# Quarter-offset table filled on the vector engine with its own semaphore, and one more wait ahead of the token transpose in the expert block

A Trainium2 kernel in raw Bass, reviewed for correctness before it was run.

## The reference

~~~python
import numpy as np
import jax
import jax.numpy as jnp
def _softmax(x, axis=-1):
    return jax.nn.softmax(x, axis=axis)
def _gelu(x):
    return jax.nn.gelu(x, approximate=True)
def _silu(x):
    return jax.nn.silu(x)
def _sigmoid(x):
    return jax.nn.sigmoid(x)
def _layernorm(x, axis=-1, eps=1e-05):
    m = jnp.mean(x, axis=axis, keepdims=True)
    v = jnp.var(x, axis=axis, keepdims=True)
    return (x - m) / jnp.sqrt(v + eps)
def _scatter_add(tgt, idx, src, axis=0):
    return tgt.at[idx].add(src)
def _segment_sum(src, seg, n):
    return jax.ops.segment_sum(src, seg, n)
kernel_name = 'mk_flamingo_gated_d1_seqx_r2_fcca64'
def setup_inputs(seed: int=0):
    np.random.seed(seed)
    _w = jnp.asarray
    def _rec_inputs():
        import jax
        import jax.numpy as jnp
        _rk = jax.random.key(seed)
        x = -0.0002928 + 1 * jax.random.normal(jax.random.fold_in(_rk, 1), (8, 512, 1024), jnp.float32)
        _lenS = 512 - jax.random.randint(jax.random.fold_in(_rk, 7), (8,), 0, max(1, 512 // 4) + 1, jnp.int32)
        _lenS2 = 512 - jax.random.randint(jax.random.fold_in(_rk, 8), (8,), 0, max(1, 512 // 4) + 1, jnp.int32)
        _ctx_2048P = jax.random.normal(jax.random.fold_in(_rk, 11), (8, 16, 1024), jnp.float32)
        _ctx_2048c = jax.random.dirichlet(jax.random.fold_in(_rk, 511), 0.3 * jnp.ones((16,), jnp.float32), (8, 512))
        _ctx_2048t = jnp.einsum('bsk,bkd->bsd', _ctx_2048c, _ctx_2048P)
        _ctx_2048t = _ctx_2048t * jax.lax.rsqrt(jnp.mean(jnp.square(_ctx_2048t)) + 1e-12) * 0.953939
        ctx_2048 = -1.39393e-06 + 0.999914 * (_ctx_2048t + 0.3 * jax.random.normal(jax.random.fold_in(_rk, 611), (8, 512, 1024), jnp.float32))
        _g = jax.random.normal(jax.random.fold_in(_rk, 9001), (2, 1), jnp.float32)
        _g = jnp.sign(_g) * jnp.maximum(jnp.abs(_g), 1.0) + (_g == 0) * 1.0
        g_xattn = _g[0]
        g_ffn = _g[1]
        return (x, ctx_2048, g_xattn, g_ffn)
    x, ctx_2048, g_xattn, g_ffn = _rec_inputs()
    def _L0_xattn_setup():
        import jax, jax.numpy as jnp
        import numpy as np
        B, S, E, NH = (2, 512, 1024, 16)
        DH = E // NH
        EPS = 1e-06
        def _mlstm_forward(q, k, v, Wi, bi, Wf, bf, ln_scale):
            b, s, e = q.shape
            nh = Wi.shape[1]
            dh = e // nh
            x = jnp.concatenate([q, k, v], axis=-1)
            ig = (x @ Wi + bi).transpose(0, 2, 1)[..., None]
            fg = (x @ Wf + bf).transpose(0, 2, 1)[..., None]
            split = lambda t: t.reshape(b, s, nh, dh).transpose(0, 2, 1, 3)
            qh, kh, vh = (split(q), split(k), split(v))
            log_f = jax.nn.log_sigmoid(fg)
            log_f_cum = jnp.concatenate([jnp.zeros((b, nh, 1, 1), q.dtype), jnp.cumsum(log_f, axis=2)], axis=2)
            fg_mat = log_f_cum - jnp.transpose(log_f_cum, (0, 1, 3, 2))
            ltr = jnp.tril(jnp.ones((s, s), dtype=bool))
            log_fg = jnp.where(ltr, fg_mat[:, :, 1:, 1:], -jnp.inf)
            log_D = log_fg + jnp.transpose(ig, (0, 1, 3, 2))
            max_log_D = jnp.max(log_D, axis=-1, keepdims=True)
            D = jnp.exp(log_D - max_log_D)
            qk = jnp.einsum('bhsd,bhtd->bhst', qh, kh) / jnp.sqrt(jnp.asarray(dh, q.dtype))
            C = qk * D
            normalizer = jnp.maximum(jnp.abs(C.sum(-1, keepdims=True)), jnp.exp(-max_log_D))
            Cn = C / (normalizer + EPS)
            h = jnp.einsum('bhst,bhtd->bhsd', Cn, vh)
            mu = h.mean(-1, keepdims=True)
            var = ((h - mu) ** 2).mean(-1, keepdims=True)
            hn = (h - mu) * jax.lax.rsqrt(var + EPS)
            hn = hn * ln_scale.reshape(1, nh, 1, dh)
            return hn.transpose(0, 2, 1, 3).reshape(b, s, e)
        key = jax.random.key(seed)
        ks = jax.random.split(key, 6)
        q = jax.random.normal(ks[0], (B, S, E), dtype=jnp.float32)
        k = jax.random.normal(ks[1], (B, S, E), dtype=jnp.float32)
        v = jax.random.normal(ks[2], (B, S, E), dtype=jnp.float32)
        Wi = jax.random.normal(ks[3], (3 * E, NH), dtype=jnp.float32) * 0.02
        bi = jax.random.normal(ks[4], (NH,), dtype=jnp.float32) * 0.1
        Wf = jax.random.normal(ks[5], (3 * E, NH), dtype=jnp.float32) * 0.02
        bf = jnp.linspace(3.0, 6.0, NH, dtype=jnp.float32)
        ln_scale = jnp.ones((E,), dtype=jnp.float32)
        return {'q': q, 'k': k, 'v': v, 'Wi': Wi, 'bi': bi, 'Wf': Wf, 'bf': bf, 'ln_scale': ln_scale}
    _L0_xattn_all = _L0_xattn_setup()
    _L0_xattn_in = {k: v for k, v in _L0_xattn_all.items() if k in ('Wi', 'bi', 'Wf', 'bf', 'ln_scale')}
    del _L0_xattn_all
    def _L0_ffn_setup():
        import jax, jax.numpy as jnp
        import numpy as np
        B, S, D = (2, 1024, 1024)
        E, TOP_K = (16, 2)
        F_EXP, F_SH = (512, 1024)
        def _reference_tuple_inner(hidden_states, router_w, gate_w, up_w, down_w, shared_gate_w, shared_up_w, shared_down_w):
            b, s, d = hidden_states.shape
            flat = hidden_states.reshape(-1, d)
            T = flat.shape[0]
            router_logits = flat @ router_w.T
            probs = jax.nn.softmax(router_logits, axis=-1)
            topk_w, topk_idx = jax.lax.top_k(probs, TOP_K)
            topk_w = topk_w / jnp.sum(topk_w, axis=-1, keepdims=True)
            shared = jax.nn.silu(flat @ shared_gate_w) * (flat @ shared_up_w) @ shared_down_w
            flat_idx = topk_idx.reshape(-1)
            flat_w = topk_w.reshape(-1)
            token_ids = jnp.repeat(jnp.arange(T), TOP_K)
            order = jnp.argsort(flat_idx)
            sorted_tok = token_ids[order]
            sorted_w = flat_w[order]
            group_sizes = jnp.bincount(flat_idx, length=E).astype(jnp.int32)
            xs = flat[sorted_tok]
            g = jax.lax.ragged_dot(xs, gate_w, group_sizes)
            u = jax.lax.ragged_dot(xs, up_w, group_sizes)
            h = jax.nn.silu(g) * u
            dn = jax.lax.ragged_dot(h, down_w, group_sizes)
            routed = jnp.zeros_like(flat).at[sorted_tok].add(sorted_w[:, None] * dn)
            output = (shared + routed).reshape(b, s, d)
            return (output, router_logits)
        key = jax.random.key(seed)
        ks = jax.random.split(key, 8)
        scale = 0.02
        return {'hidden_states': jax.random.normal(ks[0], (B, S, D), jnp.float32), 'router_w': jax.random.normal(ks[1], (E, D), jnp.float32) * scale, 'gate_w': jax.random.normal(ks[2], (E, D, F_EXP), jnp.float32) * scale, 'up_w': jax.random.normal(ks[3], (E, D, F_EXP), jnp.float32) * scale, 'down_w': jax.random.normal(ks[4], (E, F_EXP, D), jnp.float32) * scale, 'shared_gate_w': jax.random.normal(ks[5], (D, F_SH), jnp.float32) * scale, 'shared_up_w': jax.random.normal(ks[6], (D, F_SH), jnp.float32) * scale, 'shared_down_w': jax.random.normal(ks[7], (F_SH, D), jnp.float32) * scale}
    _L0_ffn_all = _L0_ffn_setup()
    _L0_ffn_in = {k: v for k, v in _L0_ffn_all.items() if k in ('router_w', 'gate_w', 'up_w', 'down_w', 'shared_gate_w', 'shared_up_w', 'shared_down_w')}
    del _L0_ffn_all
    return {'x': x, 'ctx_2048': ctx_2048, 'g_xattn': g_xattn, 'g_ffn': g_ffn, 'L0_xattn_Wi': _L0_xattn_in['Wi'], 'L0_xattn_bi': _L0_xattn_in['bi'], 'L0_xattn_Wf': _L0_xattn_in['Wf'], 'L0_xattn_bf': _L0_xattn_in['bf'], 'L0_xattn_ln_scale': _L0_xattn_in['ln_scale'], 'L0_ffn_router_w': _L0_ffn_in['router_w'], 'L0_ffn_gate_w': _L0_ffn_in['gate_w'], 'L0_ffn_up_w': _L0_ffn_in['up_w'], 'L0_ffn_down_w': _L0_ffn_in['down_w'], 'L0_ffn_shared_gate_w': _L0_ffn_in['shared_gate_w'], 'L0_ffn_shared_up_w': _L0_ffn_in['shared_up_w'], 'L0_ffn_shared_down_w': _L0_ffn_in['shared_down_w']}
def reference(x, ctx_2048, g_xattn, g_ffn, L0_xattn_Wi, L0_xattn_bi, L0_xattn_Wf, L0_xattn_bf, L0_xattn_ln_scale, L0_ffn_router_w, L0_ffn_gate_w, L0_ffn_up_w, L0_ffn_down_w, L0_ffn_shared_gate_w, L0_ffn_shared_up_w, L0_ffn_shared_down_w):
    import jax
    import jax.numpy as jnp
    def _L0_xattn_ref(q, k, v, Wi, bi, Wf, bf, ln_scale):
        import jax, jax.numpy as jnp
        import numpy as np
        B, S, E, NH = (2, 512, 1024, 16)
        DH = E // NH
        EPS = 1e-06
        def _mlstm_forward(q, k, v, Wi, bi, Wf, bf, ln_scale):
            b, s, e = q.shape
            nh = Wi.shape[1]
            dh = e // nh
            x = jnp.concatenate([q, k, v], axis=-1)
            ig = (x @ Wi + bi).transpose(0, 2, 1)[..., None]
            fg = (x @ Wf + bf).transpose(0, 2, 1)[..., None]
            split = lambda t: t.reshape(b, s, nh, dh).transpose(0, 2, 1, 3)
            qh, kh, vh = (split(q), split(k), split(v))
            log_f = jax.nn.log_sigmoid(fg)
            log_f_cum = jnp.concatenate([jnp.zeros((b, nh, 1, 1), q.dtype), jnp.cumsum(log_f, axis=2)], axis=2)
            fg_mat = log_f_cum - jnp.transpose(log_f_cum, (0, 1, 3, 2))
            ltr = jnp.tril(jnp.ones((s, s), dtype=bool))
            log_fg = jnp.where(ltr, fg_mat[:, :, 1:, 1:], -jnp.inf)
            log_D = log_fg + jnp.transpose(ig, (0, 1, 3, 2))
            max_log_D = jnp.max(log_D, axis=-1, keepdims=True)
            D = jnp.exp(log_D - max_log_D)
            qk = jnp.einsum('bhsd,bhtd->bhst', qh, kh) / jnp.sqrt(jnp.asarray(dh, q.dtype))
            C = qk * D
            normalizer = jnp.maximum(jnp.abs(C.sum(-1, keepdims=True)), jnp.exp(-max_log_D))
            Cn = C / (normalizer + EPS)
            h = jnp.einsum('bhst,bhtd->bhsd', Cn, vh)
            mu = h.mean(-1, keepdims=True)
            var = ((h - mu) ** 2).mean(-1, keepdims=True)
            hn = (h - mu) * jax.lax.rsqrt(var + EPS)
            hn = hn * ln_scale.reshape(1, nh, 1, dh)
            return hn.transpose(0, 2, 1, 3).reshape(b, s, e)
        return _mlstm_forward(q, k, v, Wi, bi, Wf, bf, ln_scale)
    def _L0_ffn_ref(hidden_states, router_w, gate_w, up_w, down_w, shared_gate_w, shared_up_w, shared_down_w):
        import jax, jax.numpy as jnp
        import numpy as np
        B, S, D = (2, 1024, 1024)
        E, TOP_K = (16, 2)
        F_EXP, F_SH = (512, 1024)
        def _reference_tuple_inner(hidden_states, router_w, gate_w, up_w, down_w, shared_gate_w, shared_up_w, shared_down_w):
            b, s, d = hidden_states.shape
            flat = hidden_states.reshape(-1, d)
            T = flat.shape[0]
            router_logits = flat @ router_w.T
            probs = jax.nn.softmax(router_logits, axis=-1)
            topk_w, topk_idx = jax.lax.top_k(probs, TOP_K)
            topk_w = topk_w / jnp.sum(topk_w, axis=-1, keepdims=True)
            shared = jax.nn.silu(flat @ shared_gate_w) * (flat @ shared_up_w) @ shared_down_w
            flat_idx = topk_idx.reshape(-1)
            flat_w = topk_w.reshape(-1)
            token_ids = jnp.repeat(jnp.arange(T), TOP_K)
            order = jnp.argsort(flat_idx)
            sorted_tok = token_ids[order]
            sorted_w = flat_w[order]
            group_sizes = jnp.bincount(flat_idx, length=E).astype(jnp.int32)
            xs = flat[sorted_tok]
            g = jax.lax.ragged_dot(xs, gate_w, group_sizes)
            u = jax.lax.ragged_dot(xs, up_w, group_sizes)
            h = jax.nn.silu(g) * u
            dn = jax.lax.ragged_dot(h, down_w, group_sizes)
            routed = jnp.zeros_like(flat).at[sorted_tok].add(sorted_w[:, None] * dn)
            output = (shared + routed).reshape(b, s, d)
            return (output, router_logits)
        return _reference_tuple_inner(hidden_states, router_w, gate_w, up_w, down_w, shared_gate_w, shared_up_w, shared_down_w)[0]
    x = x + jnp.tanh(g_xattn[0]) * _L0_xattn_ref(_layernorm(x, axis=-1), ctx_2048, ctx_2048, L0_xattn_Wi, L0_xattn_bi, L0_xattn_Wf, L0_xattn_bf, L0_xattn_ln_scale)
    x = x + jnp.tanh(g_ffn[0]) * _L0_ffn_ref(_layernorm(x, axis=-1), L0_ffn_router_w, L0_ffn_gate_w, L0_ffn_up_w, L0_ffn_down_w, L0_ffn_shared_gate_w, L0_ffn_shared_up_w, L0_ffn_shared_down_w)
    return x
_drawn_inputs = setup_inputs
def setup_inputs(seed=0):
    import zlib
    import numpy as np
    out = dict(_drawn_inputs(seed))
    spreads = {'L0_xattn_ln_scale': (1.0, 0.2)}
    factors = {'L0_xattn_bi': 64.0}
    for name, (base, spread) in spreads.items():
        noise = np.random.default_rng([zlib.crc32(name.encode()), seed]).standard_normal(out[name].shape)
        drawn = base * np.exp(spread * noise) if base else spread * noise
        out[name] = jnp.asarray(drawn.astype(out[name].dtype))
    for name, factor in factors.items():
        out[name] = (out[name] * factor).astype(out[name].dtype)
    return out
~~~

## The kernel before

This version failed with a data race:

~~~text
RaceCondition: Serialization hazard (Pool instruction with Q7 core 0 writing SBUF partitions 32-47 then Pool instruction with Q7 core 2 writing SBUF partitions 32-47): the earlier instruction is Pool instruction #16 and engine Pool is only synchronized with Pool instructions through #13 when the current instruction issues; two Q7 cores both reading, or both writing, the same 16 SBUF partitions at the same time can corrupt data and hang the Pool engine (seen on trn2 hardware). Make the Pool engine wait for the earlier instruction's completion before it issues the current one.
Earlier instruction:
I-900 :  PL Memset out=[dt.int32@quarter_set+128:[[4, 32], [1, 4]]] mode=Const constant=1  update:S[pool_set]++1
Current instruction:
I-903 :  PL Iota out=[dt.int32@tok_all_set:[[32, 128], [1, 32]]] pattern=[[512, 32]] base=0 channel_multiplier=4  update:S[pool_set]++1
~~~

Parts that the change does not touch are left out, as marked.

~~~python
from contextlib import ExitStack
import numpy as np
import concourse.bass as bass
from concourse import mybir
from concourse.alu_op_type import AluOpType as ALU
P = 128
B, S, D = 8, 512, 1024
T = B * S
NH, DH = 16, 64
NE, FE, FS = 16, 512, 1024
KD = D // P
NCH = T // P
CPB = S // P
HV = DH + 1
HG = 4
NG = NH // HG
LN_EPS, H_EPS = 1e-5, 1e-6
MIN_TILES = 2
MAX_TILES = 2 * T // P + MIN_TILES * NE + 2
CAP = T
SPARE = MAX_TILES - 2 * T // P
PIECES = 12
GUP = 8
NEG = -3.0e38
SLOTS = 4
def ge(eng, sem, n):
    if isinstance(n, int) and n <= 0:
        return
    eng.wait_ge(sem, n)
def ge_apart(eng, past, *waits):
    for sem, n in waits:
        ge(eng, sem, n)
    eng.sem_inc(past, 1)
class Chain:
    def __init__(self, eng, sem):
# ... lines 36 to 39 left out
    def settle(self):
        self.eng.wait_ge(self.sem, self.n)
    def settle_apart(self, past):
        ge_apart(self.eng, past, (self.sem, self.n))
    def link(self, ins):
        self.step(ins)
        self.settle()
def mix_block(nc, t, keep):
    f32, f32r, i32, u32 = mybir.dt.float32, mybir.dt.float32r, mybir.dt.int32, mybir.dt.uint32
    ACT, AX = mybir.ActivationFunctionType, mybir.AxisListType
    with ExitStack() as ctx:
        def sb(name, shape, dt=f32):
            return ctx.enter_context(nc.sbuf_tensor(name, shape, dt))
        def pb(name, shape, dt=f32):
            return ctx.enter_context(nc.psum_tensor(name, shape, dt))
        def sem(name):
            return ctx.enter_context(nc.semaphore(name))
# ... lines 57 to 100 left out
        nrm, mu, var = sb("nrm", [P, 2, NH]), sb("mu", [P, 2, NH]), sb("var", [P, 3, NH])
        lg, mx, ix = sb("lg", [P, NE]), sb("mx", [P, 8]), sb("ix", [P, 8], u32)
        hot = sb("hot", [P, 3, NE])
        hot_acc = keep["hot_acc"]
        scr = sb("scr", [P, 2, NE])
        posf, posi = sb("posf", [P, 2]), sb("posi", [P, 2, 2], i32)
        tok = sb("tok", [P, 2], i32)
        ew = sb("ew", [P, 3])
        eidx, rank, wts, tgf = keep["eidx"], keep["rank"], keep["wts"], keep["tgf"]
        p_tr = pb("p_tr", [P, 4, P])
        p_sc = [pb(f"p_sc{n}", [P, HG, P]) for n in range(2)]
        p_u = [pb(f"p_u{n}", [P, 512]) for n in range(2)]
        p_g, p_up = pb("p_g", [P, FE]), pb("p_up", [P, FE])
        p_small = pb("p_small", [P, 512])
        p_gate = p_small[:, 0:P]
        p_row = p_small[0:NH, P:3 * P]
        p_col = p_small[:, 384:448]
        p_dec = p_small[:, 448:448 + KD]
        p_logit = p_small[:, 456:456 + 2 * NE]
        p_rank = p_small[:, 488:488 + NE]
        past = sem("past")
        scale_in = sem("scale_in")
        const_in, table_in, scat0, scat1 = sem("const_in"), sem("table_in"), sem("scat0"), sem("scat1")
        x_in = sem("x_in")
        ct_in = [sem(f"ct_in{n}") for n in range(2)]
        cv_in = [sem(f"cv_in{n}") for n in range(2)]
        g_out, s_out, sf_in, sx_rdy = sem("g_out"), sem("s_out"), sem("sf_in"), sem("sx_rdy")
        gb_in = [sem(f"gb_in{n}") for n in range(2)]
        x1_in = [sem(f"x1_in{n}") for n in range(2)]
        z_out = keep["mid_out"]
        w0_in = keep["w0_in"]
        cnt_ps, cnt_step = sem("cnt_ps"), sem("cnt_step")
        idx, idx_q, quarter = keep["idx"], keep["idx_q"], keep["quarter"]
        idx_in, idx_rdy, row0_in = keep["idx0_in"], keep["idx0_rdy"], keep["row0_in"]
        gu0_hi, gu0_split = keep["gu0_hi"], keep["gu0_split"]
        xn_out = sem("xn_out")
        fill_in = sem("fill_in")
        wp_in = [sem(f"wp_in{n}") for n in range(SLOTS)]
        w_hi_rdy, w_split = sem("w_hi_rdy"), sem("w_split")
        pool_set, dve_set, act_set = sem("pool_set"), sem("dve_set"), sem("act_set")
        dve_steps, scaled_rdy = sem("dve_steps"), sem("scaled_rdy")
        var1, rs1_rdy, q_rdy = sem("var1"), sem("rs1_rdy"), sem("q_rdy")
        q_ps, q_sb, qs_sb = sem("q_ps"), sem("q_sb"), sem("qs_sb")
        xn_ps, xh_sb, xl_sb = sem("xn_ps"), sem("xh_sb"), sem("xl_sb")
        h_ps, hh_sb, hl_sb = sem("h_ps"), sem("hh_sb"), sem("hl_sb")
        gu_ps, tanh_rdy, silu_rdy, h_rdy = sem("gu_ps"), sem("tanh_rdy"), sem("silu_rdy"), sem("h_rdy")
        y_ps, z_rdy = sem("y_ps"), sem("z_rdy")
        gates_ps, gparts_rdy, absf_rdy, lnf_rdy = sem("gates_ps"), sem("gparts_rdy"), sem("absf_rdy"), sem("lnf_rdy")
        gt_ps, neg_g_rdy, rows_rdy, cols_ps, cols_rdy = (sem("gt_ps"), sem("neg_g_rdy"), sem("rows_rdy"),
                                                         sem("cols_ps"), sem("cols_rdy"))
        dec_rdy, decm_rdy, dec_ps = sem("dec_rdy"), sem("decm_rdy"), sem("dec_ps")
        dec_sb = sem("dec_sb")
        gb_rdy, d_rdy, ks_rdy = sem("gb_rdy"), sem("d_rdy"), sem("ks_rdy")
        sc_ps, c_rdy, u_ps, u_rdy, ds_ps, state_rdy = (
            sem("sc_ps"), sem("c_rdy"), sem("u_ps"), sem("u_rdy"), sem("ds_ps"), sem("state_rdy"))
        cen_rdy, sq_rdy, var_rdy, hrs_rdy, o_rdy, x1_rdy = (
            sem("cen_rdy"), sem("sq_rdy"), sem("var_rdy"), sem("hrs_rdy"), sem("o_rdy"), sem("x1_rdy"))
        var2, rs2_rdy, xn_rdy = sem("var2"), sem("rs2_rdy"), sem("xn_rdy")
        lg_ps, hot_rdy, rank_ps, pos_rdy = sem("lg_ps"), sem("hot_rdy"), sem("rank_ps"), sem("pos_rdy")
        top_rdy, ew_rdy = sem("top_rdy"), sem("ew_rdy")
        x_rows = t["x"].rearrange("(c p) d -> c p d", p=P)
        ctx_rows = t["ctx"].rearrange("(c p) (h d) -> c p h d", p=P, h=NH)
        z_rows = t["z"].rearrange("(c p) d -> c p d", p=P)
        xn_rows = t["xn"].rearrange("(c p) d -> c p d", p=P)
        y_spare = t["y"].rearrange("(c p) d -> c p d", p=P)[MAX_TILES - SPARE:MAX_TILES]
        s_rows = t["s_row"].rearrange("(o k) s -> o k s", o=2)
        sq_flat = sq[:, :, :].rearrange("p h d -> p (h d)")
        state_flat = state[:, :, :].rearrange("p k d -> p (k d)")
        wv_raw = state_flat[:, 0:2 * NH * KD].rearrange("p (k n) -> p k n", k=KD)
        rw_raw = state_flat[:, 2 * NH * KD:2 * NH * KD + NE * KD].rearrange("p (k n) -> p k n", k=KD)
        w_slot = (x1[:, 0, :], x1[:, 1, :], xn[:, :], uc[:, 1, :, :].rearrange("p h d -> p (h d)")[:, 0:D])
        TURN = ("A2", "W1", "B0", "V1", "H1", "A3", "B2", "O1", "Y1", "E1", "P1", "A4", "E2", "A1", "B1", "W2", "Y2",
                "F1", "Y3", "A5", "J1", "Y4", "N1", "W3", "B3", "A6", "L1", "N2", "T1", "W4", "S1", "Q1", "G1", "W5",
                "A9", "F2", "B4", "A7", "A8", "E3", "G2", "R1", "G3", "C1", "F3", "G4", "X1", "G5", "Q2", "C2", "G6",
                "E4", "W6", "Z1", "U1", "D1", "K7", "K8", "Q3")
        OFFSET = {"X": 3, "L": 2, "Q": 2, "T": 2, "A": 1, "S": 1, "F": 1, "B": 0, "W": 0, "C": -1, "R": -1,
                  "D": -2, "E": -2, "N": -2, "G": -2, "P": 0, "K": -3, "U": -3, "H": -3, "Y": -3, "J": -3,
                  "V": -1, "Z": -2, "O": -3}
        SHIFTED = {"U1": -2, "D1": -1, "K7": -2, "K8": -2}
        AHEAD = (("T", 1, 0), ("L", 1, 0), ("Q", 1, 0), ("Q", 2, 0), ("Q", 3, 0), ("X", 1, 1), ("A", 1, 0), ("T", 1, 1),
# ... lines 181 to 184 left out
        ORDER = list(AHEAD)
# ... lines 186 to 227 left out
        def _(sp):
# ... lines 229 to 232 left out
            def stage_d(part, b, j):
                c = b * CPB + j
                sp.dma_start(y_spare[c], x_rows[c]).then_inc(fill_in, 16)
            def stage_r(part, b, j):
                c = b * CPB + j
# ... lines 238 to 259 left out
            def stage_a(part, b, j):
                c = b * CPB + j
                if part == 4:
                    if j > 0:
                        ge_apart(sp, past, (sf_in, 32 * scaled_before(b, j)))
                        sp.wait_ge(rows_rdy, c + 1)
                        for o in range(2):
                            sp.dma_start(s_rows[o], rows[o:NH:2, 3, :]).then_inc(s_out, 16)
                    ge_apart(sp, past, (c_rdy, NG * (c - 1) + 2 if not turn_is_first(b, j) else 0))
                    ge(sp, neg_g_rdy, c + 1)
                    sp.dma_start(t["g_row"], neg_g[:, :]).then_inc(g_out, 16)
# ... lines 271 to 277 left out
            def stage_f(part, b, j):
                c = b * CPB + j
                if part == 1 and j > 0:
                    n = scaled_before(b, j)
                    ge_apart(sp, past, (u_ps, NG * (c - 1)))
                    sp.wait_ge(s_out, 32 * n + 32)
                    for o in range(2):
# ... lines 285 to 313 left out
            sp.wait_ge(dve_set, 5)
            sp.dma_start(gate_bias[0:2 * NH, :], t["gate_bias"].rearrange("(n o) -> n o", o=1)).then_inc(const_in, 16)
            sp.dma_start(rw_raw, t["rw"].rearrange("(k p) n -> p k n", p=P)).then_inc(const_in, 16)
            def load_scales():
                sp.dma_start(lns[:, :], t["ln_scale"].partition_broadcast(P)).then_inc(scale_in, 16)
                sp.dma_start(gx[:, 0:1], t["g_xattn"].partition_broadcast(P)).then_inc(scale_in, 16)
                sp.dma_start(gx[:, 1:2], t["g_ffn"].partition_broadcast(P)).then_inc(scale_in, 16)
                sp.wait_ge(pool_set, 1)
                sp.dma_start(t["lists"].rearrange("(p n) o -> p (n o)", p=P),
                             sq_flat[:, 0:(NE * CAP + P) // P].bitcast(i32)).then_inc(table_in, 16)
                for n in range(SPARE - NCH):
                    sp.dma_start(y_spare[NCH + n], x_rows[n]).then_inc(fill_in, 16)
            def stage_p(part, b, j):
                if turn_is_first(b, j):
                    load_scales()
            schedule({"P": stage_p, "X": stage_x, "R": stage_r, "W": stage_w, "A": stage_a, "D": stage_d,
                                "F": stage_f, "E": stage_e, "J": stage_j, "V": stage_v, "Z": stage_z})
            sp.wait_ge(xn_out, 16 * NCH)
            sp.wait_ge(fill_in, 16 * SPARE)
        @block.gpsimd
        def _(pool):
            nc.gpsimd.memset(sq_flat[:, 0:(NE * CAP + P) // P], 0.0).then_inc(pool_set, 1)
            nc.gpsimd.memset(ident[:, :], 0.0).then_inc(pool_set, 1)
            nc.gpsimd.memset(upper[:, :], 1.0).then_inc(pool_set, 1)
            nc.gpsimd.memset(headmask[:, :], 1.0).then_inc(pool_set, 1)
            nc.gpsimd.memset(mhalf[:, :], -0.5).then_inc(pool_set, 1)
            pool.wait_ge(pool_set, 5)
            nc.gpsimd.affine_select(out=ident[:, :], in_=ident[:, :], compare_op=ALU.not_equal, fill=1.0,
                                    base=0, pattern=[[-1, P]], channel_multiplier=1).then_inc(pool_set, 1)
            nc.gpsimd.affine_select(out=upper[:, :], in_=upper[:, :], compare_op=ALU.is_gt, fill=0.0,
                                    base=0, pattern=[[1, P]], channel_multiplier=-1).then_inc(pool_set, 1)
            nc.gpsimd.affine_select(out=headmask[:, :], in_=headmask[:, :], compare_op=ALU.is_ge, fill=0.0,
                                    base=0, pattern=[[-2, KD]], channel_multiplier=1).then_inc(pool_set, 1)
            pool.wait_ge(pool_set, 8)
            nc.gpsimd.affine_select(out=headmask[:, :], in_=headmask[:, :], compare_op=ALU.is_ge, fill=0.0,
                                    base=1, pattern=[[2, KD]], channel_multiplier=-1).then_inc(pool_set, 1)
            for a in range(4):
                nc.gpsimd.memset(keep["quarter"][32 * a:32 * a + 32, :], a).then_inc(pool_set, 1)
            nc.gpsimd.iota(tok_all[:, :], pattern=[[4 * P, NCH]], base=0, channel_multiplier=4).then_inc(pool_set, 1)
            nc.gpsimd.iota(iota_e[:, :], pattern=[[1, NE]], base=0, channel_multiplier=0,
                           allow_small_or_imprecise_dtypes=True).then_inc(pool_set, 1)
            def stage_l(part, b, j):
                c = b * CPB + j
                ge(pool, var1, c + 1)
                nc.gpsimd.tensor_tensor(rs1[:, 1:2], rs1[:, 0:1], mhalf[:, 0:1], ALU.pow).then_inc(rs1_rdy, 1)
            def stage_a(part, b, j):
                c = b * CPB + j
                if part == 7:
                    for n in range(2):
                        some = slice(n * NH // 2, (n + 1) * NH // 2)
                        ge_apart(pool, past, (gb_in[n], 16 * c + 16))
                        nc.gpsimd.affine_select(out=gbd[:, some, :], in_=gbd[:, some, :], compare_op=ALU.is_ge,
                                                fill=-1.0e30, base=0, pattern=[[0, NH // 2], [1, P]],
                                                channel_multiplier=-1).then_inc(gb_rdy, 1)
                if part == 8 and j < CPB - 1:
                    ge(pool, cols_rdy, 2 * c + 2)
                    pool.wait_ge(cv_in[j % 2], 16 * (2 * b + j // 2) + 16)
                    ge(pool, ds_ps, 2 * ((CPB - 1) * b + j))
                    nc.gpsimd.tensor_tensor(ks[:, :, :], ctx_v[:, j % 2, :, 0:DH],
                                            cols[:, j, 1, :, None].to_broadcast([P, NH, DH]),
                                            ALU.mult).then_inc(ks_rdy, 1)
            def stage_c(part, b, j):
                c = b * CPB + j
                if part == 2:
                    ge(pool, var_rdy, c + 1)
                    nc.gpsimd.tensor_tensor(var[:, 2, :], var[:, 1, :], mhalf[:, :], ALU.pow).then_inc(hrs_rdy, 1)
            def stage_d(part, b, j):
                c = b * CPB + j
                if part == 1:
                    if isinstance(c, int) and c == 0:
                        pool.wait_ge(act_set, 4)
                    ge(pool, o_rdy, c + 1)
                    nc.gpsimd.tensor_tensor(sq_flat, sq_flat, lns[:, :], ALU.mult).then_inc(scaled_rdy, 1)
            def stage_e(part, b, j):
                c = b * CPB + j
                if part == 1:
                    ge(pool, var2, c + 1)
                    nc.gpsimd.tensor_tensor(rs2[:, 1:2], rs2[:, 0:1], mhalf[:, 0:1], ALU.pow).then_inc(rs2_rdy, 1)
                if part == 4:
                    if isinstance(c, int) and c == 0:
                        pool.wait_ge(table_in, 16)
                    ge(pool, pos_rdy, c + 1)
                    for k, done in ((0, scat0), (1, scat1)):
                        ge_apart(pool, past, (done, 16 * c))
                        nc.gpsimd.indirect_dma_start(
                            out=t["lists"], out_offset=bass.IndirectOffsetOnAxis(ap=posi[:, j % 2, k:k + 1], axis=0),
                            in_=tok[:, j % 2:j % 2 + 1], in_offset=None).then_inc(done, 16)
            schedule({"L": stage_l, "A": stage_a, "C": stage_c, "D": stage_d, "E": stage_e})
            ge_apart(pool, past, (scat0, 16 * NCH), (scat1, 16 * NCH))
            for a in range(4):
                pool.dma_start(idx[32 * a:32 * a + 32, :], t["lists"][0:P, :].rearrange("(j t) w -> j (t w)", t=4)
                               ).then_inc(idx_in, 16)
            pool.wait_ge(idx_in, 64)
            nc.gpsimd.tensor_tensor(idx_q[:, :], idx[:, :], quarter[:, :], ALU.add).then_inc(idx_rdy, 1)
            ge_apart(pool, past, (xn_out, 16 * NCH), (xn_ps, 2 * NCH))
            pool.wait_ge(idx_rdy, 1)
            for n in range(4):
                nc.gpsimd.indirect_dma_start(
                    out=xn[:, 256 * n:256 * n + 256], out_offset=None,
                    in_=t["xn"].rearrange("c (a d) -> (c a) d", a=4),
                    in_offset=bass.IndirectOffsetOnAxis(ap=idx_q[:, n:n + 1], axis=0)).then_inc(row0_in, 16)
        @block.scalar
        def _(act):
            act.wait_ge(const_in, 64)
            nc.scalar.activation(rw[:, :, 0, :], rw_raw, ACT.Copy).then_inc(act_set, 1)
            def stage_p(part, b, j):
                if turn_is_first(b, j):
                    act.wait_ge(scale_in, 48)
                    nc.scalar.activation(gx[:, :], gx[:, :], ACT.Tanh).then_inc(act_set, 1)
                    act.wait_ge(act_set, 2)
                    nc.scalar.activation(lns[:, :], lns[:, :], ACT.Copy, scale=gx[:, 0:1]).then_inc(act_set, 1)
                    nc.scalar.activation(keep["tgf"][:, :], gx[:, 1:2], ACT.Copy).then_inc(act_set, 1)
            def stage_w(part, b, j):
                if part > 0 and isinstance(b, int) and b == 0 and j < 2:
                    p = 6 * j + part - 1
                    act.wait_ge(wp_in[wp_slot(p)], wp_count(p))
                    nc.scalar.activation(w_hi[:, p, :], w_slot[wp_slot(p)], ACT.Copy).then_inc(w_hi_rdy, 1)
            def stage_q(part, b, j):
                c = b * CPB + j
                if part > 1:
                    n = part - 2
                    ge(act, sc_ps, NG * (c - 1))
                    ge(act, qs_sb, scaled_before(b, max(j - 1, 0)) if j else (CPB - 1) * b)
                    act.wait_ge(q_ps, 2 * c + n + 1)
                    nc.scalar.activation(q_t[:, j % 2, 4 * n:4 * n + 4, :], p_tr[:, :, :], ACT.Copy).then_inc(q_sb, 1)
            def stage_t(part, b, j):
                c = b * CPB + j
                ge(act, sc_ps, NG * (c - 1))
                nc.scalar.dma_start(ctx_t[:, j % 2], t["ctx_t"][c]).then_inc(ct_in[j % 2], 16)
# ... lines 443 to 518 left out
                    act.wait_ge(gu_ps, NCH)
                    for n in range(2):
                        act.wait_ge(w0_in[n], 16)
                    for p in range(GUP):
                        nc.scalar.activation(w_hi[:, p, :], stage[:, p, :], ACT.Copy).then_inc(gu0_hi, 1)
            schedule({"T": stage_t, "O": stage_o, "P": stage_p, "W": stage_w, "Q": stage_q, "F": stage_f, "N": stage_n, "A": stage_a, "B": stage_b, "C": stage_c, "E": stage_e,
                                 "U": stage_u, "H": stage_h})
        @block.vector
        def _(dve):
            chain = Chain(dve, dve_steps)
            step, settle, link = chain.step, chain.settle, chain.link
            nc.vector.memset(ones[:, :], 1.0).then_inc(dve_set, 1)
            nc.vector.memset(hot_acc[:, :], 0.0).then_inc(dve_set, 1)
            for n in range(2):
                nc.vector.memset(ctx_v[:, n, :, DH:HV], 1.0).then_inc(dve_set, 1)
            nc.vector.memset(gate_bias[:, :], 0.0).then_inc(dve_set, 1)
            dve.wait_ge(pool_set, 11)
            idv = ident[0:NH, 0:NH].rearrange("p (j o) -> p o j", o=2)
            nc.vector.tensor_reduce(out=headsel[:, 0:1], in_=idv[:, 0, :], axis=AX.X, op=ALU.add).then_inc(dve_set, 1)
            nc.vector.tensor_reduce(out=headsel[:, DH:DH + 1], in_=idv[:, 1, :], axis=AX.X, op=ALU.add).then_inc(dve_set, 1)
            nc.vector.tensor_reduce(out=fold[:, :], in_=ident[:, :].rearrange("p (g n) -> p n g", n=2 * NH), axis=AX.X, op=ALU.add).then_inc(dve_set, 1)
            dve.wait_ge(dve_set, 8)
            for o in (0, DH):
                nc.vector.tensor_copy(headsel[:, o + 1:o + DH], headsel[:, o:o + 1].to_broadcast([NH, DH - 1])
                                      ).then_inc(dve_set, 1)
            dve.wait_ge(const_in, 64)
            nc.vector.tensor_tensor(w_gate[:, KD:2 * KD, :], w_gate[:, KD:2 * KD, :], wv_raw, ALU.add).then_inc(dve_set, 1)
            dve.wait_ge(act_set, 1)
            nc.vector.tensor_tensor(rw[:, :, 1, :], rw_raw, rw[:, :, 0, :].bitcast(f32), ALU.subtract).then_inc(dve_set, 1)
            dve.wait_ge(dve_set, 12)
            def stage_w(part, b, j):
                if part > 0 and isinstance(b, int) and b == 0 and j < 2:
                    p = 6 * j + part - 1
                    dve.wait_ge(w_hi_rdy, p + 1)
                    nc.vector.tensor_tensor(w_lo[:, p, :], w_slot[wp_slot(p)], w_hi[:, p, :].bitcast(f32), ALU.subtract
                                            ).then_inc(w_split, 1)
            def stage_l(part, b, j):
                c = b * CPB + j
                dve.wait_ge(x_in, 16 * c + 16)
                step(nc.vector.bn_stats(st1[:, 0, :], x[:, 0:512]))
                step(nc.vector.bn_stats(st1[:, 1, :], x[:, 512:1024]))
                chain.settle_apart(past)
                link(nc.vector.bn_aggr(mv1[:, :], st1[:, :, :].rearrange("p a b -> p (a b)")))
                nc.vector.tensor_scalar(rs1[:, 0:1], mv1[:, 1:2], LN_EPS, None, ALU.add).then_inc(var1, 1)
            def stage_q(part, b, j):
                c = b * CPB + j
                if part == 1:
                    dve.wait_ge(rs1_rdy, c + 1)
                    nc.vector.tensor_scalar(x[:, :], x[:, :], mv1[:, 0:1], rs1[:, 1:2],
                                            ALU.subtract, ALU.mult).then_inc(q_rdy, 1)
            def stage_a(part, b, j):
                c = b * CPB + j
                if part == 2:
                    dve.wait_ge(gates_ps, c + 1)
                    nc.vector.tensor_scalar(gparts[:, :], p_gate, gate_bias[:, 0:1], None, ALU.add).then_inc(gparts_rdy, 1)
                if part == 3:
                    dve.wait_ge(gt_ps, c + 1)
                    f = p_row[:, P:2 * P]
                    link(nc.vector.tensor_copy(logf[:, :], f))
                    nc.vector.scalar_tensor_tensor(out=absf[:, :], in0=logf[:, :], scalar=-1.0, in1=logf[:, :], op0=ALU.mult,
                                                   op1=ALU.max).then_inc(absf_rdy, 1)
                if part == 4:
                    dve.wait_ge(lnf_rdy, 2 * c + 2)
                    dve.wait_ge(absf_rdy, c + 1)
                    link(nc.vector.scalar_tensor_tensor(out=logf[:, :], in0=logf[:, :], scalar=0.0, in1=lnf[:, :],
                                                        op0=ALU.min, op1=ALU.subtract))
                    now, was = j % 2, (j + 1) % 2
                    f0 = 0.0 if j == 0 else fcum[:, was, P - 1:P]
                    g0 = NEG if j == 0 else gmax[:, was, P - 1:P]
                    link(nc.vector.tensor_tensor_scan(fcum[:, now, :], ones[0:NH, :], logf[:, :], f0,
                                                      ALU.mult, ALU.add))
                    link(nc.vector.tensor_tensor(rows[:, 0, :], p_row[:, 0:P], fcum[:, now, :], ALU.subtract))
                    link(nc.vector.tensor_tensor_scan(gmax[:, now, :], ones[0:NH, :], rows[:, 0, :], g0,
# ... lines 592 to 675 left out
            def stage_e(part, b, j):
                c = b * CPB + j
                if part == 1:
# ... lines 679 to 683 left out
                    step(nc.vector.bn_stats(st2[:, 1, :], x1[:, j % 2, 512:1024]))
                    chain.settle_apart(past)
                    link(nc.vector.bn_aggr(mv2[:, :], st2[:, :, :].rearrange("p a b -> p (a b)")))
                    nc.vector.tensor_scalar(rs2[:, 0:1], mv2[:, 1:2], LN_EPS, None, ALU.add).then_inc(var2, 1)
# ... lines 688 to 693 left out
                if part == 3:
                    dve.wait_ge(lg_ps, c + 1)
                    link(nc.vector.tensor_copy(lg[:, :], p_logit[:, 0:NE]))
                    step(nc.vector.tensor_tensor(lg[:, :], p_logit[:, NE:2 * NE], lg[:, :], ALU.add))
                    chain.settle_apart(past)
                    step(nc.vector.max(mx[:, :], lg[:, :]))
                    chain.settle_apart(past)
                    link(nc.vector.max_index(ix[:, :], mx[:, :], lg[:, :]))
                    nc.vector.tensor_tensor(ew[:, 0:1], mx[:, 1:2], mx[:, 0:1], ALU.subtract).then_inc(top_rdy, 1)
# ... lines 703 to 792 left out
        def _(pe):
            pe.wait_ge(pool_set, 11)
            pe.wait_ge(dve_set, 12)
            pe.wait_ge(const_in, 64)
# ... lines 797 to 818 left out
            def stage_a(part, b, j):
# ... lines 820 to 838 left out
                if part == 5:
                    ge_apart(pe, past, (rows_rdy, c + 1))
                    which = [r for r in range(3) if not (r == 1 and j == CPB - 1)]
                    for r in which:
# ... lines 843 to 957 left out
def ffn_block(nc, t, keep):
    f32, f32r, i32 = mybir.dt.float32, mybir.dt.float32r, mybir.dt.int32
    ACT, AX = mybir.ActivationFunctionType, mybir.AxisListType
    with ExitStack() as ctx:
        tag = "b"
        def sb(name, shape, dt=f32):
            return ctx.enter_context(nc.sbuf_tensor(f"{name}_{tag}", shape, dt))
        def sem(name):
            return ctx.enter_context(nc.semaphore(f"{name}_{tag}"))
# ... lines 967 to 974 left out
        p_g = ctx.enter_context(nc.psum_tensor(f"p_g_{tag}", [P, FE], f32))
        p_up = ctx.enter_context(nc.psum_tensor(f"p_up_{tag}", [P, FE], f32))
        p_h = ctx.enter_context(nc.psum_tensor(f"p_h_{tag}", [P, FE // P, P], f32))
        p_y = [ctx.enter_context(nc.psum_tensor(f"p_y{n}_{tag}", [P, 512], f32)) for n in range(2)]
        r0, r1 = keep["x1"][:, 0, :], keep["x1"][:, 1, :]
        idx, idx_q, quarter, starts_i = keep["idx"], keep["idx_q"], keep["quarter"], keep["starts_i"]
        first_row = sb("first_row", [P, NE])
        hot = sb("hot", [P, 2 * NCH, NE])
        slot_f, slot_i = sb("slot_f", [P, 2 * NCH]), sb("slot_i", [P, 2 * NCH], i32)
        past = sem("past")
        wg_in, wu_in, wd_in = keep["w0_in"]
        xs_in = sem("xs_in")
        x_in, idx_in, idx_rdy, mid_out = keep["row0_in"], keep["idx0_in"], keep["idx0_rdy"], keep["mid_out"]
        base_in, y_out, z_out, r0_in, r1_in = sem("base_in"), sem("y_out"), sem("z_out"), sem("r0_in"), sem("r1_in")
        gu_hi, gu_split, d_hi, d_split = keep["gu0_hi"], keep["gu0_split"], sem("d_hi"), sem("d_split")
        x_turned, xt_hi_rdy, xt_rdy = sem("x_turned"), sem("xt_hi_rdy"), sem("xt_rdy")
        gu_ps, tanh_rdy, silu_step, h_rdy = sem("gu_ps"), sem("tanh_rdy"), sem("silu_step"), sem("h_rdy")
        ht_ps, ht_hi_rdy, ht_rdy = sem("ht_ps"), sem("ht_hi_rdy"), sem("ht_rdy")
# ... lines 993 to 1027 left out
        def _(sp):
# ... lines 1029 to 1082 left out
            sp.wait_ge(z_out, 16 * (NCH + 1))
        @block.gpsimd
        def _(pool):
            def rows_of(i, e, c, first):
                if c is None:
# ... lines 1088 to 1092 left out
                    for a in range(4):
                        pool.dma_start(idx[32 * a:32 * a + 32, :],
                                       list_parts[bass.ds(part, 1)].rearrange("o (j t) w -> (o j) (t w)", t=4)
                                       ).then_inc(idx_in, 16)
                    ge_apart(pool, past, (idx_in, 64 * i + 64))
                    ge_apart(pool, past, (x_in, 64 * i))
                    nc.gpsimd.tensor_tensor(idx_q[:, :], idx[:, :], quarter[:, :], ALU.add).then_inc(idx_rdy, 1)
                    ge_apart(pool, past, (idx_rdy, i + 1))
                ge_apart(pool, past, (x_turned, i))
                if c is None:
                    for n in range(4):
                        nc.gpsimd.indirect_dma_start(
                            out=xg_parts[:, n, :], out_offset=None, in_=xn_flat,
                            in_offset=bass.IndirectOffsetOnAxis(ap=idx_q[:, n:n + 1], axis=0)).then_inc(x_in, 16)
# ... lines 1107 to 1119 left out
            def gather(k, c):
                if isinstance(c, int) and c == 1:
# ... lines 1122 to 1125 left out
                    pool.wait_ge(slots_rdy, 1)
                ge_apart(pool, past, (z_rdy, k))
                fetch(k, c, slot_now, ((r0, r0_in), (r1, r1_in)))
            def fetch(k, c, slot, places):
                for m in range(2):
                    nc.gpsimd.tensor_copy(slot[:, m:m + 1], slot_i[:, bass.ds(2 * k + m, 1)]).then_inc(slot_step, 1)
                ge_apart(pool, past, (slot_step, 2 * c))
                for m, (r, done) in enumerate(places):
                    nc.gpsimd.indirect_dma_start(
                        out=r, out_offset=None, in_=t["y"],
                        in_offset=bass.IndirectOffsetOnAxis(ap=slot[:, m:m + 1], axis=0)).then_inc(done, 16)
            def finish(i, q, e, c):
                ge_apart(pool, past, (gu_split, GUP * (NE + 1)))
                fetch(c - 1, c, slot_last, tuple(zip(last_r, last_in)))
            tiles(pool, body, finish)
# ... lines 1141 to 1172 left out
                if callable(q):
                    q = q()
                if not (isinstance(i, int) and i < 2) and (c is None or isinstance(c, int) and c < 2):
                    y_right(q)
                if prev:
                    h_high(i)
                act.wait_ge(gu_ps, i + 1)
                nc.scalar.activation(th[:, :], p_g[:, :], ACT.Tanh, scale=0.5).then_inc(tanh_rdy, 1)
                if not last:
                    x_high(i + 1)
                if prev == "routed":
                    y_left(q)
                if first:
                    split_d(i, e, prev)
            x_high(0)
            tiles(act, body, lambda i, q, e, c: h_high(i))
        @block.vector
        def _(dve):
            def split(p, sem_hi, n_hi, sem_lo):
                dve.wait_ge(sem_hi, n_hi)
                nc.vector.tensor_tensor(w_lo[:, p, :], stage[:, p, :], w_hi[:, p, :].bitcast(f32), ALU.subtract
                                        ).then_inc(sem_lo, 1)
            def split_gu(i, e):
                dve.wait_ge(wg_in, 16 * e + 16)
                dve.wait_ge(wu_in, 16 * e + 16)
                ge(dve, gu_ps, i)
                for p in range(GUP // 2 if isinstance(i, int) and i == 0 else 0, GUP):
                    split(p, gu_hi, GUP * e + (p + 1), gu_split)
            def split_d(e):
                for p in range(GUP, PIECES):
                    split(p, d_hi, (PIECES - GUP) * e + (p - GUP + 1), d_split)
            def h_low(i):
                dve.wait_ge(ht_hi_rdy, i)
                nc.vector.tensor_tensor(ht_lo[:, :, :], p_h[:, :, :], ht_hi[:, :, :].bitcast(f32), ALU.subtract
                                        ).then_inc(ht_rdy, 1)
            def turn_x(i, c):
                if c is None or isinstance(c, int) and c == 0:
                    dve.wait_ge(x_in, 64 * i + 64)
                else:
                    dve.wait_ge(xs_in, 64 * c)
                nc.vector.transpose(x_t[:, :, :].rearrange("p k (j t) -> p t k j", t=4),
                                    xg_parts[:, :, :].rearrange("p t (k d) -> p t k d", k=KD)).then_inc(x_turned, 1)
            def x_low(i):
                for n in range(2):
                    dve.wait_ge(xt_hi_rdy, 2 * i + (n + 1))
                    nc.vector.tensor_tensor(xt_lo[:, 4 * n:4 * n + 4, :], x_t[:, 4 * n:4 * n + 4, :],
                                            xt_hi[:, 4 * n:4 * n + 4, :].bitcast(f32), ALU.subtract).then_inc(xt_rdy, 1)
            def silu_up(i):
                dve.wait_ge(tanh_rdy, i + 1)
                nc.vector.scalar_tensor_tensor(out=th[:, :], in0=th[:, :], scalar=1.0, in1=p_g[:, :],
                                               op0=ALU.add, op1=ALU.mult).then_inc(silu_step, 1)
                dve.wait_ge(silu_step, i + 1)
                nc.vector.scalar_tensor_tensor(out=h[:, :], in0=th[:, :], scalar=0.5, in1=p_up[:, :],
                                               op0=ALU.mult, op1=ALU.mult).then_inc(h_rdy, 1)
            def join(q, c):
                k = c - 1
                final = isinstance(c, int) and c == NCH
                near, far = last_r if final else (r0, r1)
                base = last_base if final else base_row[:, :]
                dve.wait_ge(*((last_base_in, 16) if final else (base_in, 16 * c)))
                dve.wait_ge(*((last_in[0], 16) if final else (r0_in, 16 * c)))
                nc.vector.tensor_scalar(near, near, keep["wts"][:, bass.ds(2 * k, 1)], None, ALU.mult
                                        ).then_inc(join_step, 1)
                dve.wait_ge(*((last_in[1], 16) if final else (r1_in, 16 * c)))
                dve.wait_ge(join_step, 4 * k + 1)
                nc.vector.scalar_tensor_tensor(out=near, in0=far, scalar=keep["wts"][:, bass.ds(2 * k + 1, 1)],
                                               in1=near, op0=ALU.mult, op1=ALU.add).then_inc(join_step, 1)
                dve.wait_ge(join_step, 4 * k + 2)
                if isinstance(c, int) and c == 1:
                    dve.wait_ge(y_out, 16 * q)
                ge(dve, z_out, 16 * k)
                for n in range(2):
                    half = slice(512 * n, 512 * n + 512)
# ... lines 1246 to 1290 left out
        def _(pe):
# ... lines 1292 to 1308 left out
            def body(i, q, e, c, first, prev, last):
                ge(pe, h_rdy, i)
                for k in range(KD):
                    if k % 4 == 0:
                        pe.wait_ge(xt_rdy, 2 * i + (k // 4 + 1))
                    pe.wait_ge(gu_split, GUP * e + (k + 1))
                    for m, (a, w) in enumerate(trio):
# ... lines 1316 to 1327 left out
def build(nc, t):
    f32 = mybir.dt.float32
    with ExitStack() as ctx:
        shapes = {"ident": [P, P], "iota_e": [P, NE], "hot_acc": [P, NE], "tgf": [P, 1],
                  "eidx": [P, 2 * NCH], "rank": [P, 2 * NCH], "wts": [P, 2 * NCH]}
        t["s_row"] = nc.dram_tensor("mid_s_row", (NH, P), f32, kind="Internal").ap()
        keep = {n: ctx.enter_context(nc.sbuf_tensor(n, s, f32)) for n, s in shapes.items()}
        f32r, i32 = mybir.dt.float32r, mybir.dt.int32
        for n, s, dt in (("stage", [P, PIECES, D], f32), ("w_hi", [P, PIECES, D], f32r), ("w_lo", [P, PIECES, D], f32r),
                         ("xn", [P, D], f32), ("x1", [P, 2, D], f32), ("idx", [P, 4], i32), ("quarter", [P, 4], i32), ("idx_q", [P, 4], i32), ("starts_i", [P, 2, NE + 1], i32)):
            keep[n] = ctx.enter_context(nc.sbuf_tensor(n, s, dt))
        for n in ("idx0_in", "idx0_rdy", "row0_in", "gu0_hi", "gu0_split"):
            keep[n] = ctx.enter_context(nc.semaphore(n))
        keep["w0_in"] = [ctx.enter_context(nc.semaphore(n)) for n in ("wg_in", "wu_in", "wd_in")]
        keep["mid_out"] = [ctx.enter_context(nc.semaphore(f"mid_out{n}")) for n in range(2)]
        mix_block(nc, t, keep)
        ffn_block(nc, t, keep)
def kernel(**inputs):
# ... lines 1346 to 1375 left out
    for name, value in given.items():
        value = _np.ascontiguousarray(value)
        arrays[f"in_{name}"] = value
        t[name] = nc.dram_tensor(f"in_{name}", value.shape, _mybir.dt.from_np(value.dtype), kind="ExternalInput").ap()
    for name, shape, dt in (("x1", (T, D), f32), ("xn", (T, D), f32), ("z", (T, D), f32), ("g_row", (NH, P), f32),
                            ("lists", (NE * CAP + P, 1), i32), ("y", (MAX_TILES * P, D), f32)):
        t[name] = nc.dram_tensor(f"mid_{name}", shape, dt, kind="Internal").ap()
    out = nc.dram_tensor("out_0", (T, D), f32, kind="ExternalOutput").ap()
# ... lines 1384 to 1388 left out
~~~

## The change

The int32 table `quarter` holds 0 to 3 by 32-partition group and turns token rows into quarter-row indices for the gather. The change takes its four partial-partition memsets out of the Pool engine's setup, where consecutive Pool instructions of different partition ranges collided. VectorE now writes the table during an early turn and signals `quarter_set`, which Pool awaits before its first index add. In the expert block, `turn_x` also waits until the previous tile's low-part split has finished with `x_t` before transposing the next tile into it.

~~~diff
--- before.py
+++ after.py
@@ -133,9 +133,9 @@
         idx, idx_q, quarter = keep["idx"], keep["idx_q"], keep["quarter"]
         idx_in, idx_rdy, row0_in = keep["idx0_in"], keep["idx0_rdy"], keep["row0_in"]
         gu0_hi, gu0_split = keep["gu0_hi"], keep["gu0_split"]
         xn_out = sem("xn_out")
-        fill_in = sem("fill_in")
+        fill_in, quarter_set = sem("fill_in"), sem("quarter_set")
         wp_in = [sem(f"wp_in{n}") for n in range(SLOTS)]
         w_hi_rdy, w_split = sem("w_hi_rdy"), sem("w_split")
         pool_set, dve_set, act_set = sem("pool_set"), sem("dve_set"), sem("act_set")
         dve_steps, scaled_rdy = sem("dve_steps"), sem("scaled_rdy")
@@ -346,10 +346,8 @@
                                     base=0, pattern=[[-2, KD]], channel_multiplier=1).then_inc(pool_set, 1)
             pool.wait_ge(pool_set, 8)
             nc.gpsimd.affine_select(out=headmask[:, :], in_=headmask[:, :], compare_op=ALU.is_ge, fill=0.0,
                                     base=1, pattern=[[2, KD]], channel_multiplier=-1).then_inc(pool_set, 1)
-            for a in range(4):
-                nc.gpsimd.memset(keep["quarter"][32 * a:32 * a + 32, :], a).then_inc(pool_set, 1)
             nc.gpsimd.iota(tok_all[:, :], pattern=[[4 * P, NCH]], base=0, channel_multiplier=4).then_inc(pool_set, 1)
             nc.gpsimd.iota(iota_e[:, :], pattern=[[1, NE]], base=0, channel_multiplier=0,
                            allow_small_or_imprecise_dtypes=True).then_inc(pool_set, 1)
             def stage_l(part, b, j):
@@ -402,8 +400,9 @@
             ge_apart(pool, past, (scat0, 16 * NCH), (scat1, 16 * NCH))
             for a in range(4):
                 pool.dma_start(idx[32 * a:32 * a + 32, :], t["lists"][0:P, :].rearrange("(j t) w -> j (t w)", t=4)
                                ).then_inc(idx_in, 16)
+            ge_apart(pool, past, (quarter_set, 4))
             pool.wait_ge(idx_in, 64)
             nc.gpsimd.tensor_tensor(idx_q[:, :], idx[:, :], quarter[:, :], ALU.add).then_inc(idx_rdy, 1)
             ge_apart(pool, past, (xn_out, 16 * NCH), (xn_ps, 2 * NCH))
             pool.wait_ge(idx_rdy, 1)
@@ -551,8 +550,11 @@
                     p = 6 * j + part - 1
                     dve.wait_ge(w_hi_rdy, p + 1)
                     nc.vector.tensor_tensor(w_lo[:, p, :], w_slot[wp_slot(p)], w_hi[:, p, :].bitcast(f32), ALU.subtract
                                             ).then_inc(w_split, 1)
+                if part == 1 and b == 0 and j == 2:
+                    for a in range(4):
+                        nc.vector.memset(quarter[32 * a:32 * a + 32, :], a).then_inc(quarter_set, 1)
             def stage_l(part, b, j):
                 c = b * CPB + j
                 dve.wait_ge(x_in, 16 * c + 16)
                 step(nc.vector.bn_stats(st1[:, 0, :], x[:, 0:512]))
@@ -1205,8 +1207,9 @@
                 dve.wait_ge(ht_hi_rdy, i)
                 nc.vector.tensor_tensor(ht_lo[:, :, :], p_h[:, :, :], ht_hi[:, :, :].bitcast(f32), ALU.subtract
                                         ).then_inc(ht_rdy, 1)
             def turn_x(i, c):
+                ge(dve, xt_rdy, 2 * i)
                 if c is None or isinstance(c, int) and c == 0:
                     dve.wait_ge(x_in, 64 * i + 64)
                 else:
                     dve.wait_ge(xs_in, 64 * c)
~~~

## The check

The check is the build for the chip, then a run in the instruction-level simulator with its race detector on. The run must end, and the outputs must be finite and agree with the reference within bounds. The ways it can end:

A. it passes
B. a data race: two accesses to the same memory (SBUF, PSUM or DRAM) that nothing orders, a PSUM bank conflict among them
C. a semaphore race: a wait that different increments can meet, or an increment or clear that is not ordered with a wait and can change what the wait sees
D. deadlock or hang: instructions wait on each other for ever, whether the build finds the cycle, the simulator stops, or the run times out
E. NaN or inf turns up in an output or on the way
F. wrong values: finite, but they differ from the reference by more than the check allows
G. a read of memory that was never written or still holds another tile's data, or an access out of bounds
H. the build refuses the kernel: no space, an operand or instruction that the hardware rules do not allow, or a check of the builder such as low-precision accumulation
I. the chip stops the program with an error

## The review, before the run

**The reported hazard.** The Pool memsets on partitions 32a to 32a+31 let Q7 core 0 write partitions 32-47, which core 2 writes in the next `iota`. With them gone, the setup runs memsets, `affine_select`s and two `iota`s. None of the visible calls starts at a nonzero partition. The later Pool compute calls (`tensor_tensor`, `affine_select`, `tensor_copy`) take all partitions. The `idx[32 * a:...]` writes are DMAs. This hazard looks closed.

**`pool_set` counts.** There are five memsets, three `affine_select`s, one more `affine_select` and two `iota`s, so 11 increments. `dve.wait_ge(pool_set, 11)` and `pe.wait_ge(pool_set, 11)` now cover the whole setup. With the old total of 15 they did not. `wait_ge(pool_set, 5)` and `wait_ge(pool_set, 8)` come before the removed lines and keep their meaning. `dve_set` still reaches 12, because the new memsets use another semaphore.

**`quarter`.**
- VectorE writes it with four memsets, each incrementing `quarter_set`.
- Pool reads it after `ge_apart(pool, past, (quarter_set, 4))`, and 4 is the total if the branch is emitted once.
- Pool's later reads in the expert block follow that wait on the same engine.
- No later writer is visible. The start partitions 0, 32, 64 and 96 and the values 0 to 3 in int32 are ordinary.
- Pool awaits `quarter_set` only after its whole schedule, and what VectorE waits for from Pool ahead of these writes comes before that wait, so no cycle arises.

**The guard.** `if part == 1 and b == 0 and j == 2` lacks the `isinstance(b, int)` used just above it. If `b` is a register in some turns, the comparison could raise at build or emit the memsets again. Repeated memsets would write the same values and leave `quarter_set` above 4. The neighbouring branch needs `b` to be a plain 0 for the weight pieces, and `"W1"` is in `TURN` at offset 0, so the (0, 2) call should exist. The schedule's body is not shown, so this stays partly open.

**`ge(dve, xt_rdy, 2 * i)`.** `x_low` adds two per tile, so tiles 0 to i-1 give exactly 2i. At i = 0 `ge` returns without a wait. `x_t` is a single buffer, so `x_low(i-1)` has to precede `turn_x(i)` on VectorE anyway, and the wait cannot block on a later instruction. ScalarE's reads of `x_t` are covered because `x_low` waits `xt_hi_rdy` up to 2(i-1)+2 = 2i. `xt_rdy` has one visible producer, VectorE.

**First gather.**
- Four index DMAs give `idx_in` 64, and `idx_rdy` becomes 1.
- Four gathers give `row0_in` 64, matching `64 * i + 64` at i = 0.
- `xn` is overwritten only after `xn_out` and `xn_ps` reach their totals.
- In later tiles `x_in` at 64i protects `idx_q`, and `x_turned` at i protects the gather buffer.

**Layout.** Tokens are stored times four. Partition 32a+j, part t holds quarter a of slot 4j+t. The 32x32 block transpose puts feature 256a+32k+d at partition 32a+d, chunk k, column 4j+t. Columns are therefore in slot order, as the output needs. Expert weights must use the same feature order, and that preparation is not shown. The fp32 index values are small and the add is an integer one.

**Unwritten reads and space.** Empty list slots are zero from `table_in`, so they gather token 0. One more semaphore leaves the count below the 256 on the core, of which some are reserved. No SBUF or PSUM is added.

**Least trusted.** The previous run stopped at Pool instruction 16, so that run never exercised the gather and transpose path of the expert block. Another hazard there, or a mismatch with the hidden weight layout, would appear only now. The unguarded `b == 0` comes second.

Chances: A 0.56, B 0.14, C 0.04, D 0.07, E 0.02, F 0.07, G 0.03, H 0.06, I 0.01.

Forecast: A.

## The result

The version passed the check.

## Why

**The reported hazard.** In the failed version, the memset I-900 writes `quarter` at an offset of 128 elements with a row of 4, so it starts at partition 32 and is the trip `a = 1`. The message says Q7 core 0 wrote partitions 32-47 in it. The full-height `iota` I-903 gives those partitions to core 2.

Program order did not help. Pool was synchronized only through instruction #13, and the memset was #16. The Trainium skill's "GPSIMD Engine Reference" says consecutive Pool instructions are not a barrier between cores.

The new version removes the four partial-height memsets from Pool. The Pool compute calls printed for the setup now all start at partition 0. The earlier failure and this pass together decide that this hazard is gone. A Pool wait between the memsets and the `iota` would also fit the message's own advice; that is not run.

**The `quarter` handover.** VectorE now writes the table and Pool reads it, so a semaphore has to order them. Each memset carries `.then_inc(quarter_set, 1)`, and Pool issues `ge_apart(pool, past, (quarter_set, 4))` before the first `nc.gpsimd.tensor_tensor(idx_q[:, :], idx[:, :], quarter[:, :], ALU.add)`. The loop gives 4 increments.

Without that wait, Pool would wait on nothing that the memsets signal; their order would rest on later VectorE signals that Pool awaits for other reasons, such as `var1`, and that is not run. With a guard that never held, Pool would wait for ever. The pass shows that the branch was emitted and that `b == 0` built. It does not show directly that it was emitted only once.

**Counts on the old semaphore.** `pool_set` now totals 5 memsets, 4 `affine_select`s and 2 `iota`s, which is 11. The waits `dve.wait_ge(pool_set, 11)` and `pe.wait_ge(pool_set, 11)` therefore cover the whole setup. With the four extra increments the total was 15, and 11 could be met before either `iota` finished. What that alone would have done is not run, since the failure came first. Putting the new increments on `pool_set` or `dve_set` would have raised their totals, though VectorE issues the memsets after its own waits for 11 and 12; a separate semaphore leaves the totals alone.

**The wait in `turn_x`.** `x_low` adds 2 to `xt_rdy` per tile. `ge(dve, xt_rdy, 2 * i)` thus waits for both halves of tiles 0 to i-1 before the transpose overwrites `x_t`. At i = 0 `ge` returns at once. A count of `2 * i + 2` would make the transpose wait on its own tile's `x_low`, which needs that transpose, and the kernel would hang. Because `x_low` itself waits on `xt_hi_rdy`, the line also covers the high-part pass.

No run shown reached this place without the line, since the earlier one stopped in the setup. Whether the line was needed is therefore not settled.

**The index values.** `tok_all` holds four times the token number, from `pattern=[[4 * P, NCH]]` and `channel_multiplier=4`. Adding 0 to 3 by 32-partition group picks one 256-column quarter of a row in the view `"c (a d) -> (c a) d"`. A wrong constant in one group would fetch finite but wrong features. The pass shows the outputs were within bounds.

## On a chip

No run on a chip is shown, so the pass leaves open whether the chip shows an ordering effect that the simulator's race detector does not model. The hazard removed here is one the tool message itself says was seen on trn2 hardware; for the rest of the kernel nothing shown speaks about the chip.

## The review in hindsight

The forecast was right. The deciding step was to treat the move as a new cross-engine handover and count it: four increments on `quarter_set` against Pool's wait for 4, `pool_set` back at 11, and 2i increments on `xt_rdy` before tile i.

One detail was misread. The review says "The previous run stopped at Pool instruction 16". In the message, #16 is the earlier instruction, the memset I-900; the run stopped at the current instruction, the `iota` I-903. The conclusion drawn from it, that the run never reached the expert block, still stands.

The doubt about `b == 0` was fair to leave open, because the schedule's body is among the lines left out. The pass closes it as far as building and reaching 4 go.

## What to carry to other kernels

A Pool instruction on a slice of partitions that starts above partition 0 can put a different Q7 core on those partitions than a full-height one does, so look for a completion wait or an explicit drain between Pool instructions that share partitions but start at different partitions, adjacent or not (here two memsets stood between I-900 and I-903). When such a write moves to another engine, give it its own semaphore, add the wait at the reader, and recount every wait on the semaphore it left. A fix to an early failure says nothing about code the failed run never reached, so check that code separately.
